# Neighbour aggregation in float32r: y kept as a high and a low part, with the row ring, one-hots and y staging buffers laid out anew

A Trainium2 kernel in raw Bass, reviewed for correctness before it was run.

## The reference

~~~python
import numpy as np
import jax
import jax.numpy as jnp
def _softmax(x, axis=-1):
    return jax.nn.softmax(x, axis=axis)
def _gelu(x):
    return jax.nn.gelu(x, approximate=True)
def _silu(x):
    return jax.nn.silu(x)
def _sigmoid(x):
    return jax.nn.sigmoid(x)
def _layernorm(x, axis=-1, eps=1e-05):
    m = jnp.mean(x, axis=axis, keepdims=True)
    v = jnp.var(x, axis=axis, keepdims=True)
    return (x - m) / jnp.sqrt(v + eps)
def _scatter_add(tgt, idx, src, axis=0):
    return tgt.at[idx].add(src)
def _segment_sum(src, seg, n):
    return jax.ops.segment_sum(src, seg, n)
kernel_name = 'mk_gnn_ffn_d1_gnn_r8_7a94a8'
def setup_inputs(seed: int=0):
    np.random.seed(seed)
    _w = jnp.asarray
    def _rec_inputs():
        import jax
        import jax.numpy as jnp
        _gk = jax.random.key(seed)
        x = -0.0003713 + 1 * jax.random.normal(jax.random.fold_in(_gk, 1), (6250, 256), jnp.float32)
        src = jax.random.randint(jax.random.fold_in(_gk, 2), (100000,), 0, 6250, jnp.int32)
        dst = jnp.minimum((6250 * jax.random.uniform(jax.random.fold_in(_gk, 3), (100000,)) ** 2.0).astype(jnp.int32), 49999)
        _o = jnp.argsort(dst, stable=True)
        src = src[_o]
        dst = dst[_o]
        return (x, src, dst)
    x, src, dst = _rec_inputs()
    def _L0_gnn_setup():
        import jax, jax.numpy as jnp
        import numpy as np
        N, E, D_IN, D_OUT = (6250, 200000, 256, 256)
        key = jax.random.key(seed)
        k1, k2, k3, k4, k5, k6 = jax.random.split(key, 6)
        x = jax.random.normal(k1, (N, D_IN), dtype=jnp.float32)
        edge_index = jax.random.randint(k2, (2, E), 0, N, dtype=jnp.int64)
        s = 1.0 / np.sqrt(D_IN)
        W1 = jax.random.uniform(k3, (D_OUT, D_IN), minval=-s, maxval=s, dtype=jnp.float32)
        b1 = jax.random.uniform(k4, (D_OUT,), minval=-s, maxval=s, dtype=jnp.float32)
        W2 = jax.random.uniform(k5, (D_OUT, D_IN), minval=-s, maxval=s, dtype=jnp.float32)
        b2 = jax.random.uniform(k6, (D_OUT,), minval=-s, maxval=s, dtype=jnp.float32)
        return {'x': x, 'W1': W1, 'b1': b1, 'W2': W2, 'b2': b2, 'edge_index': edge_index}
    _L0_gnn_all = _L0_gnn_setup()
    _L0_gnn_in = {k: v for k, v in _L0_gnn_all.items() if k in ('W1', 'b1', 'W2', 'b2')}
    del _L0_gnn_all
    def _L0_ffn_setup():
        import jax, jax.numpy as jnp
        import numpy as np
        B, S, D, H, E, K = (8, 1024, 256, 1024, 8, 2)
        key = jax.random.key(seed)
        ks = jax.random.split(key, 7)
        s_in = 1.0 / np.sqrt(D)
        s_hid = 1.0 / np.sqrt(H)
        return {'x': jax.random.normal(ks[0], (B, S, D), dtype=jnp.float32), 'Wg': jax.random.uniform(ks[1], (E, D), jnp.float32, -s_in, s_in), 'bg': jax.random.uniform(ks[2], (E,), jnp.float32, -s_in, s_in), 'W1': jax.random.uniform(ks[3], (E, H, D), jnp.float32, -s_in, s_in), 'b1': jax.random.uniform(ks[4], (E, H), jnp.float32, -s_in, s_in), 'W2': jax.random.uniform(ks[5], (E, D, H), jnp.float32, -s_hid, s_hid), 'b2': jax.random.uniform(ks[6], (E, D), jnp.float32, -s_hid, s_hid)}
    _L0_ffn_all = _L0_ffn_setup()
    _L0_ffn_in = {k: v for k, v in _L0_ffn_all.items() if k in ('Wg', 'bg', 'W1', 'b1', 'W2', 'b2')}
    del _L0_ffn_all
    return {'x': x, 'src': src, 'dst': dst, 'L0_gnn_W1': _L0_gnn_in['W1'], 'L0_gnn_b1': _L0_gnn_in['b1'], 'L0_gnn_W2': _L0_gnn_in['W2'], 'L0_gnn_b2': _L0_gnn_in['b2'], 'L0_ffn_Wg': _L0_ffn_in['Wg'], 'L0_ffn_bg': _L0_ffn_in['bg'], 'L0_ffn_W1': _L0_ffn_in['W1'], 'L0_ffn_b1': _L0_ffn_in['b1'], 'L0_ffn_W2': _L0_ffn_in['W2'], 'L0_ffn_b2': _L0_ffn_in['b2']}
def reference(x, src, dst, L0_gnn_W1, L0_gnn_b1, L0_gnn_W2, L0_gnn_b2, L0_ffn_Wg, L0_ffn_bg, L0_ffn_W1, L0_ffn_b1, L0_ffn_W2, L0_ffn_b2):
    import jax
    import jax.numpy as jnp
    def _L0_gnn_ref(x, W1, b1, W2, b2, edge_index):
        import jax, jax.numpy as jnp
        import numpy as np
        N, E, D_IN, D_OUT = (6250, 200000, 256, 256)
        dst = edge_index[0]
        nbr = edge_index[1]
        n = x.shape[0]
        agg = jax.ops.segment_sum(x[nbr], dst, num_segments=n)
        cnt = jax.ops.segment_sum(jnp.ones((nbr.shape[0],), x.dtype), dst, num_segments=n)
        mean = agg / jnp.maximum(cnt, 1.0)[:, None]
        return x @ W1.T + b1 + mean @ W2.T + b2
    def _L0_ffn_ref(x, Wg, bg, W1, b1, W2, b2):
        import jax, jax.numpy as jnp
        import numpy as np
        B, S, D, H, E, K = (8, 1024, 256, 1024, 8, 2)
        gate_scores = jnp.einsum('bsd,ed->bse', x, Wg) + bg
        topk_scores, topk_idx = jax.lax.top_k(gate_scores, K)
        topk_probs = jax.nn.softmax(topk_scores, axis=-1)
        combine = jnp.sum(topk_probs[..., None] * jax.nn.one_hot(topk_idx, E, dtype=x.dtype), axis=-2)
        out = jnp.zeros_like(x)
        for e in range(E):
            h = jax.nn.relu(jnp.einsum('bsd,hd->bsh', x, W1[e]) + b1[e])
            y = jnp.einsum('bsh,dh->bsd', h, W2[e]) + b2[e]
            out = out + combine[..., e:e + 1] * y
        return out
    edge_index = jnp.stack([src, dst])
    x = x + _L0_gnn_ref(_layernorm(x, axis=-1), L0_gnn_W1, L0_gnn_b1, L0_gnn_W2, L0_gnn_b2, edge_index)
    x = x + _L0_ffn_ref(_layernorm(x, axis=-1)[None], L0_ffn_Wg, L0_ffn_bg, L0_ffn_W1, L0_ffn_b1, L0_ffn_W2, L0_ffn_b2)[0]
    return x
_drawn_inputs = setup_inputs
def setup_inputs(seed=0):
    import zlib
    import numpy as np
    out = dict(_drawn_inputs(seed))
    spreads = {}
    factors = {'L0_ffn_b1': 6.405, 'L0_ffn_b2': 5.036}
    for name, (base, spread) in spreads.items():
        noise = np.random.default_rng([zlib.crc32(name.encode()), seed]).standard_normal(out[name].shape)
        drawn = base * np.exp(spread * noise) if base else spread * noise
        out[name] = jnp.asarray(drawn.astype(out[name].dtype))
    for name, factor in factors.items():
        out[name] = (out[name] * factor).astype(out[name].dtype)
    return out
~~~

## The kernel before

This version passed the check below.

Parts that the change does not touch are left out, as marked.

~~~python
from contextlib import ExitStack
import concourse.bass as bass
from concourse import mybir
ALU = mybir.AluOpType
ACT = mybir.ActivationFunctionType
AX = mybir.AxisListType
F32 = mybir.dt.float32
F16 = mybir.dt.float16
I32 = mybir.dt.int32
ENG = mybir.EngineType
P = 128
N = 6250
D = 256
DK = D // P
H = 1024
HB = H // P
E = 8
K = 2
EDGES = 100000
NT = -(-N // P)
TAIL = N - (NT - 1) * P
U = 7
NB = NT // U
NP = NT * P
W = D + 1
EPS = 1e-5
EP = 125
EC = EDGES // EP
COLS = [128, 176, 240, 256]
NG = len(COLS)
COL0 = [sum(COLS[:g]) for g in range(NG + 1)]
HALVES = 2
UNIT = HALVES * P
UNITS = [-(-EP * c // UNIT) for c in COLS]
UNIT0 = [sum(UNITS[:g]) for g in range(NG + 1)]
CH = [HALVES * u for u in UNITS]
SEGS = [-(-(u + NT - 1) // 8) * 8 for u in UNITS]
SEG0 = [sum(SEGS[:g]) for g in range(NG + 1)]
RUN = SEGS[0:NG - 1] + [UNITS[NG - 1] + NT - 1]
ALL = SEG0[NG - 1] + RUN[NG - 1]
CHMAX, UMAX, SMAX = max(CH), max(UNITS), max(SEGS)
COUNTS = 1023
assert SEG0[NG] <= COUNTS
RU = 8
BACK = 4
WIDE = 16
BW = NT + 1
TH = WIDE // 2 * BW
RT = [c // WIDE for c in COLS]
RT0 = [sum(RT[:g]) for g in range(NG + 1)]
OH0 = [2 * a for a in RT0]
PC = 8
BY_ACT = 4
FIRST_PLACED = (33, 50)
PT = [c // PC for c in COLS]
PT0 = [sum(PT[:g]) for g in range(NG + 1)]
OHB = 3
QUAD = 4
SEG_BANKS = (0, 1, 2, 3, 6, 7)
NPS = len(SEG_BANKS)
YB = 12
AHEAD = 10
BY_DVE = 4
LAG = 2
FAR = 4
PB = 3
# ... lines 67 to 69 left out
COUNT, START, RANK, WHERE, PLACE = zip(*(parts_of(n - 16) for n in SEGS[0:NG - 1]))
TABLE = [(r[1] + 6, r[1] + 10, r[1] + 14, n - 15, n - 11, n - 7) for r, n in zip(RANK, SEGS)]
SELF = (4, 118)
PAIRS = -(-NT // 2)
STEPS = 2 * PAIRS + 4
# ... lines 75 to 78 left out
FIRST = UNITS[NG - 1] - 3
DRAIN = FIRST + NT + 18
TINY = 1e-30
assert SELF[1] + 4 <= FIRST
UE = U * E
CHUNK = [0, 14, 35, 42, 49]
NCH = len(CHUNK) - 1
LATE = 35
TC = 7
RX = 3
NA = 10
RING3 = SEG0[NG - 1] + FIRST
RANKED = 32
LATE_BESIDE = {0: range(35, 37), 1: range(37, 42), 2: range(42, 47), 3: range(47, 49)}
TAKEN = (3, 8)
def bank_of(n):
    return SEG_BANKS[n % NPS] if n < RING3 else (n - RING3) % 3
def free_after(n):
    return n - NPS + 1 if n < RING3 else max(RING3, n - 3 + 1)
NOWHERE = 1 << 20
T = 128
TT = T // P
def most_blocks(n, buckets, size):
    return (n + buckets * (size - 1)) // size
TILES = most_blocks(K * N, E, T)
TILES += TILES % 2
SLOTS = TILES * T
SC = SLOTS // P
COLS_E = K * NT
TX = -(-COLS_E // TC)
FB = CHUNK[1]
COLS_A = K * FB
TA = COLS_A // TC
SB = SC - NA
assert NA * T + E * (T - 1) <= COLS_A * P and COLS_A % TC == 0 and NA % 2 == 0 and TT == 1
def scaled_before(g, c):
    return PT0[g] * PC + c - (PC - BY_ACT) * PT[0] if g else c // PC * BY_ACT + c % PC
class Count:
    def __init__(self):
        self.k = 0
    def value(self):
        return self.k
    def up(self):
        self.k += 1
        return self.k
def share(window, total, k):
    a, b = window
    if not a <= k < b:
        return range(0)
    return range(total * (k - a) // (b - a), total * (k - a + 1) // (b - a))
def gnn_moe(nc, x, xt, src, dst, gw1t, gw2t, gb1, gb2, wgt, bg, w1, b1, w2, b2, out):
    ytab = nc.dram_tensor("ytab", [NP, D], F32, kind="Internal").ap()
    xtab = nc.dram_tensor("xtab", [NP + 1, D], F32, kind="Internal").ap()
    ptab = nc.dram_tensor("ptab", [K * NP, 1], F32, kind="Internal").ap()
    xtab_a = nc.dram_tensor("xtab_a", [FB * P + 1, D], F32, kind="Internal").ap()
    ptab_a = nc.dram_tensor("ptab_a", [COLS_A * P, 1], F32, kind="Internal").ap()
    with ExitStack() as ctx:
        def sb(name, shape, dt=F32):
            return ctx.enter_context(nc.sbuf_tensor(name, shape, dt))
        def sem(name):
            return ctx.enter_context(nc.semaphore(name))
        bank = [ctx.enter_context(nc.psum_tensor(f"bank{i}", [P, 512], F32)) for i in range(8)]
        rank_a, rank_b = bank[4:6]
        placed, misc = rank_a, rank_b
        ident = sb("ident", [P, P])
        ones = sb("ones", [P, P])
        before = sb("before", [P, P])
        iota = sb("iota", [P, P + 1])
# ... lines 147 to 153 left out
        part = sb("part", [P, 3])
        node = sb("node", [P, NT, D])
        agg = sb("agg", [P, NT * W])
        agg3 = agg[:, :].rearrange("p (t w) -> p t w", w=W)
        xT = agg[:, 0:NT * D].rearrange("p (i k n) -> p i k n", i=NB, k=DK)
        xn = sb("xn", [P, U, D])
        total, less_mean, square = (sb(n, [P, NT]) for n in ("total", "less_mean", "square"))
        std = sb("std", [P, NT])
        rstd = sb("rstd", [P, NT])
        eps = sb("eps", [P, 1])
        rcnt = sb("rcnt", [P, NT])
        gw = sb("gw", [P, 2, DK, D])
        gb = sb("gb", [P, 2, D])
        gate_w = sb("gate_w", [P, DK, E])
        gate_b = sb("gate_b", [P, E])
        ROOM = 23100
        arena = sb("arena", [P, ROOM])
        room = [0]
        def take(n, dt=F32):
            a = room[0]
            room[0] += n
            assert room[0] <= ROOM
            v = arena[:, a:a + n]
            return v if dt is F32 else v.bitcast(dt)
        def take16(n):
            return take(-(-n // 2), F16)[:, 0:n]
        rows_flat = take(RU * HALVES * W)
        rows = rows_flat.rearrange("p (r h w) -> p r h w", h=HALVES, w=W)
        free_from = room[0]
        val1 = take(EC)
        blk2 = take16(2 * EC).rearrange("p (c r) -> p c r", r=2)
        val1_2 = take16(2 * COLS[0]).rearrange("p (c r) -> p c r", r=2)
        val2_2 = take16(2 * EC).rearrange("p (c r) -> p c r", r=2)
        shared = room[0]
        oh = [take16(2 * TH) for _ in range(OHB)]
        assert max(4 * CHMAX, 2 * TH) <= room[0] - shared
        val_c = arena[:, shared:shared + P * PC].bitcast(F16)
        excl = arena[:, shared:shared + 2 * TH]
        prod0 = take(2 + 2 * TH)
        prod = prod0[:, 2:2 + 2 * TH]
        ohq_c = prod[:, 0:P * PC // 2].bitcast(F16)
        ohc_c = xn.rearrange("p u d -> p (u d)")[:, 0:CHMAX * PC // 2].bitcast(F16)
        pos_i, pos_t = (prod[:, k * 256:(k + 1) * 256].bitcast(I32) for k in range(2))
        got = [arena[:, shared + k * CHMAX:shared + (k + 1) * CHMAX].bitcast(I32) for k in range(4)]
        s0 = take(2 + 2 * TH)
        pos = take(max(COLS))
        pos_cq = take16(4 * max(COLS)).rearrange("p (k c r) -> p k c r", k=2, r=2)
        shared = room[0]
        ohq = [a.rearrange("p (u q) -> p u q", u=PC) for a in (take16(P * PC), take16(P * PC), ohq_c)]
        val = [a.rearrange("p (u v q) -> p u v q", v=2, q=P) for a in (take16(2 * P * PC), take16(2 * P * PC), val_c)]
        ohc = [a.rearrange("p (u c) -> p u c", u=PC) for a in (take16(CHMAX * PC), take16(CHMAX * PC), ohc_c)]
        src_i, dst_i, tmp_i = (arena[:, shared + k * EC:shared + (k + 1) * EC].bitcast(I32) for k in range(3))
        assert shared + 3 * EC <= room[0]
        free_to = room[0]
        onehot16 = [take16(QUAD * HALVES * P).rearrange("p (k m) -> p k m", m=P) for _ in range(2)]
        onehot = [take(QUAD * HALVES * P).rearrange("p (k h m) -> p k h m", h=HALVES, m=P) for _ in range(2)]
        junk = [onehot[k // 8][:, k % 8 // 2, k % 2].bitcast(F16) for k in range(2 * U)]
        rowidx = [take(CHMAX, I32) for _ in range(2)]
        lane2 = [take16(SMAX * HALVES * 2).rearrange("p (k h r) -> p k h r", h=HALVES, r=2) for _ in range(2)]
        offs, slot = ([take(SMAX, I32) for _ in range(2)] for _ in range(2))
        need = [take(SMAX // 2, I32) for _ in range(2)]
        until = [take(UMAX, I32) for _ in range(2)]
        unit, low, high, picked = (take(SMAX) for _ in range(4))
        lane_of = arena[:, room[0]:room[0] + HALVES * SMAX].rearrange("p (k h) -> p k h", h=HALVES)
        unit_i, slot_t = take(SMAX, I32), take(SMAX, I32)
        lane1 = take(CHMAX)
        laneT = take(HALVES * P).rearrange("p (h q) -> p h q", h=HALVES)
        own_b, step_b = take(P), take(P)
        ge_seg, ge_unit = take(SMAX), take(UMAX)
        c3 = [take(3) for _ in range(2)]
        floor_i = take(2, I32)
        floor_f = take(2)
        edge_b = take(2)
        room[0] = 0
        take(4 * D)
        ybuf = take(YB * D).rearrange("p (u d) -> p u d", d=D)
        room[0] = 0
        hT = take(HB * T).rearrange("p (k n) -> p k n", k=HB)
        xgT = take(2 * DK * T).rearrange("p (b k n) -> p b k n", b=2, k=DK)
        ysb = take(2 * TT * D).rearrange("p (b n d) -> p b n d", b=2, n=TT)
        assert room[0] <= free_from
        room[0] = free_from
        XT = 4
        turned = take(XT * D).rearrange("p (r d) -> p r d", d=D)
        turned2 = turned.rearrange("p (b r) d -> p b (r d)", b=2).rearrange("p b (k n) -> p b k n", k=DK)
        junk2 = take16(2 * D).rearrange("p (r d) -> p r d", d=D)
        prodx_ge = take(max(NT * E, TILES * E // 2))
        score, prodx = (a.rearrange("p (t e) -> p t e", e=E) for a in (take(NT * E), prodx_ge[:, 0:NT * E]))
        sel = [take(NT * E).rearrange("p (t e) -> p t e", e=E) for _ in range(2)]
        both_of, incl_of = take(NT * E), take(NT * E)
        fresh_of = take16(NT * E)
        top = take(K * NT).rearrange("p (k t) -> p k t", k=K)
        ex, chosen = take(NT), take(NT)
# ... lines 247 to 285 left out
        FREED = -(-a // W)
        FREED_X = -(-(a + 2 * TT * D) // W)
        G = range(NG)
        s_const, s_tail0, s_clear, s_src, s_dst, s_w, s_w2t = (sem(n) for n in (
            "consts", "tail_zeroed", "sums_cleared", "src_in", "dst_in", "weights_in", "w2t_in"))
        s_x = [sem(f"x_in{i}") for i in range(NB)]
        s_sumx, s_lm, s_lma, s_sqx, s_std, s_rstd = (sem(n) for n in ("summed", "less_mean", "less_mean_by_act", "squared", "std", "rstd"))
        s_w2s, s_w2c = sem("w2_summed"), sem("w2_centred")
        s_mm, s_y = (sem(n) for n in ("linear_done", "y_copied"))
        s_xt = [sem(f"xt_in{i}") for i in range(NB)]
        s_yst = [sem(f"y_stored{b}") for b in range(3)]
        s_ones = sem("row_ones")
        s_v = sem("vector_steps")
        s_oho, s_ohf, s_s0 = (sem(n) for n in (
            "block_onehots", "block_onehots_used", "starts_ready"))
# ... lines 301 to 341 left out
        def out_bank(j, b):
            return bank[7] if isinstance(j, int) and j < NA else bank[5 + b]
        def loaded(eng, table, a, n, top_value):
            _, at = nc.values_load_multi_w_load_instructions(
                table[0:1, a:a + n], engines=[eng], min_val=0, max_val=top_value,
# ... lines 347 to 349 left out
        @block.sync
        def _(sp):
            sp.dma_start(src_i[0:EP, :], src.rearrange("(p c) -> p c", p=EP)).then_inc(s_src, 16)
            sp.dma_start(dst_i[0:EP, :], dst.rearrange("(p c) -> p c", p=EP)).then_inc(s_dst, 16)
            def store_y(j):
                n = min(4, NT - 4 * j)
                sp.wait_ge(s_y, 4 * j + n)
                b = j % 3
                sp.dma_start(y_v[:, 4 * j:4 * j + n, :], ybuf[:, 4 * b:4 * b + n, :]).then_inc(s_yst[b], 16)
            for i in range(NB):
                full = U if i < NB - 1 else U - 1
                sp.dma_start(node[:, i * U:i * U + full, :], x_v[:, i * U:i * U + full, :]).then_inc(s_x[i], 16)
                if i == 0:
                    sp.dma_start(gw[:, 1], gw2t.rearrange("(k p) n -> p k n", p=P)).then_inc(s_w2t, 16)
                if i == NB - 1:
                    sp.wait_ge(s_tail0, 2)
                last = min((i + 1) * U * P, N) - i * U * P
                sp.dma_start(xT[:, i, :, 0:last], xt_cols[:, :, i * U * P:i * U * P + last]).then_inc(s_xt[i], 16)
                if i == NB - 1:
# ... lines 369 to 393 left out
            for v in range(UNIT0[NG]):
                sp.wait_ge(s_row[v % RU], 16 * HALVES * (v // RU + 1))
                sp.sem_inc(s_units)
                if v >= BACK:
# ... lines 398 to 404 left out
            def weights(j, b, first):
# ... lines 406 to 412 left out
                sp.dma_start(w1b[:, b].rearrange("p k h -> p (k h)"),
                             w1[bass.ds(e, 1)].rearrange("e p n -> (e p) n"), cond=new).then_inc(s_w1[b], 16)
                sp.dma_start(b1b[:, b], b1[bass.ds(e, 1)].rearrange("e p n -> (e p) n"), cond=new).then_inc(s_w1[b], 16)
                if not first:
                    sp.wait_ge(s_fo, j - 1)
                    sp.sem_inc(s_pass)
                sp.dma_start(w2b[:, b].rearrange("p k d -> p (k d)"),
                             w2[bass.ds(e, 1)].rearrange("e p n -> (e p) n"), cond=new).then_inc(s_w2[b], 16)
                sp.dma_start(b2b[:, b], b2[bass.ds(e, 1), :].to_broadcast([P, D]), cond=new).then_inc(s_w2[b], 16)
            for j in range(NA):
                weights(j, j % 2, j < 2)
# ... lines 424 to 442 left out
        def _(pool):
# ... lines 444 to 473 left out
            def cleared(i):
                at = slice(i * U, (i + 1) * U)
                pool.wait_ge(s_mm, min((i + 1) * U + 1, NT))
                pool.memset(agg3[:, at, 0:D], 0.0).then_inc(s_clear, 1)
                pool.memset(agg3[:, at, D:W], TINY).then_inc(s_clear, 1)
            for i in range(BY_DVE):
                means(i)
            for i in range(NB):
                cleared(i)
            for b in range(3):
                pool.wait_ge(s_yst[b], 16 * (5 if b == 0 else 4))
            pool.memset(rows[:, :, :, D:W], 1.0).then_inc(s_ones, 1)
            for g in G:
                pool.wait_ge(s_rowtab, g + 1)
                for k in range(UNITS[g]):
                    v = UNIT0[g] + k
                    if v >= RU:
                        pool.wait_ge(s_free, v - RU + 1)
                    for h in range(HALVES):
                        c = HALVES * k + h
                        pool.indirect_dma_start(out=rows[:, v % RU, h, 0:D], out_offset=None, in_=ytab[:, :],
                                                in_offset=bass.IndirectOffsetOnAxis(ap=rowidx[g % 2][:, c:c + 1], axis=0)).then_inc(s_row[v % RU], 16)
            for u in range(U):
                pool.wait_ge(s_xa[u], 16 * (FB // U))
            pool.wait_ge(s_h, FREED_X)
            def fetch(j, b, wait):
                pool.wait_ge(s_gst, j + 1)
# ... lines 501 to 504 left out
                for n in range(TT):
                    pool.indirect_dma_start(out=xg[:, b, n, :], out_offset=None, in_=table[:, :],
                                            in_offset=bass.IndirectOffsetOnAxis(ap=gstage[:, b, n:n + 1], axis=0)).then_inc(s_g2[b], 16)
            def fetch_weights(j, b):
                table = ptab_a if isinstance(j, int) and j < NA else ptab
                pool.wait_ge(s_pst, j + 1)
                pool.sem_inc(s_pass)
                for n in range(TT):
                    pool.indirect_dma_start(out=weight[:, b, n:n + 1], out_offset=None, in_=table[:, :],
                                            in_offset=bass.IndirectOffsetOnAxis(ap=pstage[:, b, n:n + 1], axis=0)).then_inc(s_pg[b], 16)
            def deliver(j, b, landed):
                pool.wait_ge(s_sst, j + 1)
# ... lines 517 to 557 left out
        def _(act):
            act.wait_ge(s_const, 5)
            def mean(t):
                if t % U == 0:
                    act.wait_ge(s_x[t // U], 16 if t // U < NB - 1 else 32)
                act.activation(junk[U + t % U], row_of(t), ACT.Copy, scale=-1.0 / D, accum_out=less_mean[:, t:t + 1]).then_inc(s_lma, 1)
            def squares(t):
                if t >= BY_DVE * U:
                    act.wait_ge(s_lma, t + 1 - BY_DVE * U)
                elif t % U == 0:
                    act.wait_ge(s_lm, t // U + 1)
                act.activation(junk[t % U], row_of(t), ACT.Square, bias=less_mean[:, t:t + 1], accum_out=square[:, t:t + 1]).then_inc(s_sqx, 1)
            def roots(i):
                act.wait_ge(s_sqx, (i + 1) * U)
                at = slice(i * U, (i + 1) * U)
                act.activation(std[:, at], square[:, at], ACT.Sqrt, bias=eps[:, 0:1], scale=1.0 / D).then_inc(s_std, 1)
            def keep_y(t):
                act.wait_ge(s_mm, t + 1)
                if t >= YB:
                    act.wait_ge(s_yst[t // 4 % 3], 16 * (t // YB))
                if t % U == 0:
                    act.wait_ge(s_rstd, t // U + 1)
                act.activation(ybuf[:, t % YB, :], bank[t % 4][:, 0:D], ACT.Copy, scale=rstd[:, t:t + 1]).then_inc(s_y, 1)
            def spread(t):
                if BY_DVE * U <= t + 2 < NT:
                    mean(t + 2)
                squares(t)
                if t % U == U - 1:
                    roots(t // U)
            def scaled_column(g, c):
# ... lines 588 to 593 left out
                at = slice(COL0[g] + c, COL0[g] + c + 1)
                act.activation(val[j % PB][0:EP, u, 0, :], ohq[j % PB][0:EP, u, :], ACT.Copy, scale=val1[0:EP, at]).then_inc(s_va, 1)
            for t in range(AHEAD):
                spread(t)
            for t in range(NT + 1):
                if t + AHEAD < NT:
                    spread(t + AHEAD)
                if t < NT:
                    keep_y(t)
                for c in share(FIRST_PLACED, COLS[0], t + 1):
                    if c % PC < BY_ACT:
                        scaled_column(0, c)
            def lanes_widened(q):
                act.wait_ge(s_oh16, q + 1)
                if q >= 2:
                    act.wait_ge(s_agg, QUAD * (q - 1))
                act.activation(onehot[q % 2].rearrange("p k h m -> p (k h) m"), onehot16[q % 2], ACT.Copy).then_inc(s_oh, 1)
            def turned_in(p):
                if p >= 2:
                    act.wait_ge(s_mm1, p - 1)
                first = 2 * p * P
                n = min(2 * P, N - first)
                act.dma_start(turned2[:, p % 2, :, 0:n], xt_cols[:, :, first:first + n]).then_inc(s_xT1[p % 2], 16)
            def moment(t):
                act.wait_ge(s_h, t + 1)
                act.activation(less_mean[:, t:t + 1], total[:, t:t + 1], ACT.Copy, scale=-1.0 / D).then_inc(s_nm2, 1)
            def spread_h(t):
                act.wait_ge(s_nm2, t + 1)
# ... lines 622 to 624 left out
            def roots_h(i):
                act.wait_ge(s_sq2, (i + 1) * U)
                at = slice(i * U, (i + 1) * U)
                act.activation(std[:, at], square[:, at], ACT.Sqrt, bias=eps[:, 0:1], scale=1.0 / D).then_inc(s_std2, 1)
            def turn_h(t):
                act.wait_ge(s_tr2, t + 1)
                if t >= XT:
                    act.wait_ge(s_gate, t - XT + 1)
                act.activation(turned[:, t % XT, :], bank[4 + t % 2][:, 0:D], ACT.Copy).then_inc(s_xT2, 1)
            def normed(t):
                i, u = t // U, t % U
                act.wait_ge(s_rs2, i + 1)
                if i > 0:
                    act.wait_ge(s_xst[u], 16 * i)
                    act.wait_ge(s_xa[u], 16 * min(i, FB // U))
                act.activation(xn[:, u, :], row_of(t), ACT.Identity, bias=less_mean_scaled[:, t:t + 1], scale=rstd[:, t:t + 1]).then_inc(s_xn2, 1)
            def stored(t):
                act.wait_ge(s_xn2, t + 1)
# ... lines 643 to 652 left out
            def tail(r):
# ... lines 654 to 670 left out
                if r == RANKED + 6:
                    act.wait_ge(s_pT, 1)
                    act.activation(prob_rows[0:COLS_A, :], bank[3][0:COLS_A, 0:P], ACT.Copy).then_inc(s_prow, 1)
                if r == RANKED + 7:
                    act.wait_ge(s_prow, 1)
# ... lines 676 to 686 left out
            def token_rows(j):
                act.wait_ge(s_qx, j + 1)
                if j >= RX:
                    act.wait_ge(s_px, j - RX + 1)
                act.activation(ohqv[j % RX][:, 0:TC], ohqx[j % RX][:, 0:TC], ACT.Copy, scale=part[:, 2:3]).then_inc(s_qv, 1)
            def gstaging(j, b, wait):
                if wait:
                    act.wait_ge(s_ft, j - 1)
                act.activation(gstage[:, b], gidx[:, bass.ds(j * TT, TT)], ACT.Copy).then_inc(s_gst, 1)
            def pstaging(j, b, half):
                if half is not None:
                    act.wait_ge(s_pg[b], 16 * TT * half)
                act.activation(pstage[:, b], pidx[:, bass.ds(j * TT, TT)], ACT.Copy).then_inc(s_pst, 1)
            lanes_widened(0)
            for g in G:
                for k in range(RUN[g]):
                    q = (SEG0[g] + k) // QUAD + 1
                    if k % QUAD == 0 and q < SEG0[NG] // QUAD:
                        lanes_widened(q)
                    if g < 3:
# ... lines 707 to 720 left out
            def sstaging(j, b, half):
                if half is not None:
                    act.wait_ge(s_sc2[b], half * 16 * TT)
                act.activation(sstage[:, b], oidx[:, bass.ds(j * TT, TT)], ACT.Copy).then_inc(s_sst, 1)
            tail(51)
            tail(52)
            gstaging(2, 0, True)
            for j in range(NA):
# ... lines 729 to 733 left out
                if j == 4:
                    act.wait_ge(s_pT, 2)
                    act.wait_ge(s_ptab, 16)
                    act.activation(prob_rows[0:COLS_E, :], bank[4][0:COLS_E, 0:P], ACT.Copy).then_inc(s_prow, 1)
                sstaging(j, b, j // 2 if j >= 2 else None)
                if j + 3 < NA:
# ... lines 740 to 769 left out
        def _(pe):
# ... lines 771 to 836 left out
            def lanes_picked(s):
                pe.wait_ge(s_laneT, s + 1)
                for h in range(HALVES):
                    mm = pe.matmul(misc[:, h * SMAX:h * SMAX + SEGS[s]], laneT[0:UNITS[s], h, :], picked[0:UNITS[s], 0:SEGS[s]], start=True, stop=True, skip_group_check=True)
                mm.then_inc(s_e8, 1)
            def y_part(t):
                i, u = divmod(t, U)
                if t == 0:
                    pe.wait_ge(s_w2c, 1)
                if u == 0:
                    pe.wait_ge(s_xt[i], 16)
                if t >= 4:
                    pe.wait_ge(s_y, t - 3)
                for k in range(DK):
                    mm = pe.matmul(bank[t % 4][:, 0:D], xT[:, i, k, u * P:(u + 1) * P], gw[:, 1, k, :],
                                   start=(k == 0), stop=(k == DK - 1))
                mm.then_inc(s_mm, 1)
            pe.wait_ge(s_w2t, 16)
            for k in range(DK):
                mm = pe.matmul(bank[3][:, 0:D], ones[:, :], gw[:, 1, k, :], start=(k == 0), stop=(k == DK - 1))
            mm.then_inc(s_w2s, 1)
            for t in range(RT[0]):
                count_tile(0, t)
            for t in range(NT + 1):
                if t < NT:
                    y_part(t)
                for r in share((8, 32), RT[0] + 1, t):
                    rank_part(0, r)
                if t == 33:
                    segment_blocks(0)
                if t == 36:
                    segment_bounds(0)
                for c in share(FIRST_PLACED, COLS[0], t):
                    place(0, c)
            lanes_turned(0)
            lanes_picked(0)
            pe.wait_ge(s_ones, 1)
            pe.wait_ge(s_y, NT)
            def self_part(t):
                if t % 2 == 0 and t >= 4:
                    p = t // 2 - 2
                    if p == 0:
                        pe.wait_ge(s_w1c, 2)
                    pe.wait_ge(s_xT1[p % 2], 16 * (p // 2 + 1))
# ... lines 881 to 973 left out
            for g in G:
                for k in range(RUN[g]):
                    n = SEG0[g] + k
                    if k == 0:
                        pe.wait_ge(s_tab, g + 1)
                        pe.sem_inc(s_pass)
                    if k % 16 == 0:
                        m = min(16, SEGS[g] - k)
                        at = loaded(ENG.PE, slot[g % 2], k, m, (RU - 1) * HALVES * W)
                        upto = [n_units & COUNTS for n_units in loaded(ENG.PE, need[g % 2], k // 2, m // 2, UNIT0[NG])]
                    if k % QUAD == 0:
                        pe.wait_ge(s_oh, n // QUAD + 1)
                    if k % 2 == 0:
                        pe.wait_ge(s_units, upto[k % 16 // 2])
                    if n >= NPS:
                        pe.wait_ge(s_sum, free_after(n))
                    pair = rows_flat[:, bass.ds(at[k % 16], HALVES * W)]
                    for h in range(HALVES):
                        mm = pe.matmul(bank[bank_of(n)][:, 0:W], onehot[n // QUAD % 2][:, n % QUAD, h, :], pair[:, h * W:(h + 1) * W],
                                       start=(h == 0), stop=(h == HALVES - 1))
                    mm.then_inc(s_agg, 1)
                    if k >= FAR:
                        placed_beside(g, k - FAR)
                    if k >= LAG:
                        beside(g, k - LAG)
                for k in range(RUN[g] - LAG, RUN[g]):
# ... lines 1000 to 1074 left out
        def _(v):
            n_v = Count()
            def step(ins):
                ins.then_inc(s_v, 1)
                v.wait_ge(s_v, n_v.up())
            def begun(ins):
                ins.then_inc(s_v, 1)
                n_v.up()
            def settle():
                v.wait_ge(s_v, n_v.value())
            def pairs(a, u, n):
                return a.rearrange("p (u a) r -> p u a r", a=1).to_broadcast([EP, u, n // 2, 2])
# ... lines 1087 to 1097 left out
            def starts(s):
                v.wait_ge(s_ohf, OH0[s] + RT[s])
                settle()
                for half, b in enumerate((rank_a, rank_b)):
# ... lines 1102 to 1127 left out
            def positions(s):
                C = COLS[s]
# ... lines 1130 to 1170 left out
            def segment_units(s):
# ... lines 1172 to 1176 left out
                begun(v.scalar_tensor_tensor(out=until[b][0:1, 0:UNITS[s]], in0=misc[0:1, SMAX:SMAX + UNITS[s]], scalar=float(SEG0[s]),
                                             in1=iota_c[0:1, 0:UNITS[s]], op0=ALU.add, op1=ALU.add))
                step(v.tensor_tensor(unit[:, 0:n], iota_c[:, 1:n + 1], misc[:, 0:n], ALU.subtract))
                v.sem_inc(s_unit)
                begun(v.tensor_scalar(picked[0:UNITS[s], 0:n], unit[0:UNITS[s], 0:n], float(last), part[0:UNITS[s], 0:1], ALU.min, ALU.is_equal))
                step(v.tensor_scalar(unit_i[0:1, 0:n], unit[0:1, 0:n], float(last), float(UNIT0[s]), ALU.min, ALU.add))
                begun(v.tensor_scalar(need[b][0:1, 0:n // 2], unit_i[0:1, 0:n].rearrange("p (j a) -> p j a", a=2)[:, :, 1], 1, None, ALU.add))
                step(v.tensor_scalar(slot_t[0:1, 0:n], unit_i[0:1, 0:n], RU - 1, None, ALU.bitwise_and))
                begun(v.tensor_scalar(slot[b][0:1, 0:n], slot_t[0:1, 0:n], HALVES * W, None, ALU.mult))
            def segment_bounds(s):
                n = SEGS[s]
                v.wait_ge(s_e3, s + 1)
                begun(v.scalar_tensor_tensor(out=low[:, 0:n], in0=unit[:, 0:n], scalar=-float(UNIT), in1=misc[:, 0:n], op0=ALU.mult, op1=ALU.add))
                step(v.scalar_tensor_tensor(out=high[:, 0:n], in0=unit[:, 0:n], scalar=-float(UNIT), in1=misc[:, SMAX:SMAX + n], op0=ALU.mult, op1=ALU.add))
                v.sem_inc(s_low)
# ... lines 1192 to 1206 left out
            def lanes_kept(s):
                v.wait_ge(s_e6, s + 1)
                v.tensor_copy(laneT[0:UNITS[s]].rearrange("p h q -> p (h q)"), misc[0:UNITS[s], 0:HALVES * P]).then_inc(s_laneT, 1)
            def lanes_of(s):
                n = SEGS[s]
                v.wait_ge(s_e8, s + 1)
                at = [lane_of[:, 0:n, h] for h in range(HALVES)]
                def doubled(a):
                    return a.rearrange("p (k r) -> p k r", r=1).to_broadcast([P, n, 2])
                for h in range(HALVES):
                    begun(v.scalar_tensor_tensor(out=at[h], in0=low[:, 0:n], scalar=part[:, h:h + 1], in1=misc[:, h * SMAX:h * SMAX + n],
                                                 op0=ALU.is_le, op1=ALU.mult))
                settle()
                for h in range(HALVES):
                    begun(v.scalar_tensor_tensor(out=lane2[s % 2][:, 0:n, h, :], in0=doubled(high[:, 0:n]), scalar=part[:, h:h + 1],
                                                 in1=doubled(at[h]), op0=ALU.is_gt, op1=ALU.mult))
                settle()
                v.sem_inc(s_tab)
            def sums(i):
                v.wait_ge(s_x[i], 16 if i < NB - 1 else 32)
                at = slice(i * U, (i + 1) * U)
                v.tensor_reduce(total[:, at], node[:, at, :], AX.X, ALU.add).then_inc(s_sumx, 1)
            def reciprocals(i):
                v.wait_ge(s_std, i + 1)
                v.reciprocal(rstd[:, i * U:(i + 1) * U], std[:, i * U:(i + 1) * U]).then_inc(s_rstd, 1)
            s_, d_, t_ = src_i[0:EP, :], dst_i[0:EP, :], tmp_i[0:EP, :]
            def twice(a, at):
                return a[:, at].rearrange("p (c r) -> p c r", r=1).to_broadcast([EP, at.stop - at.start, 2])
            first, rest = slice(0, COLS[0]), slice(COLS[0], EC)
# ... lines 1236 to 1253 left out
            v.wait_ge(s_dst, 16)
            step(v.tensor_scalar(s_, d_, 7, 7, ALU.bitwise_and, ALU.logical_shift_left))
            step(v.tensor_tensor(val2_2[0:EP], twice(t_, slice(0, EC)), twice(s_, slice(0, EC)), ALU.add))
            sums(3)
            reciprocals(1)
            for t in range(RT[0] + 1):
                rank_slot(0, t)
                if t == 0:
                    step(v.tensor_scalar(t_, d_, 3, None, ALU.logical_shift_right))
                    step(v.tensor_scalar(val1[0:EP, :], t_, 1.0, None, ALU.add))
                    begun(v.tensor_copy(val1_2[0:EP], twice(val1[0:EP, :], first)))
                if t in (2, 4, 7):
                    reciprocals(2 + (2, 4, 7).index(t))
            positions(0)
            segment_steps(0)
            settle()
            reciprocals(5)
            for i in range(PT[0]):
                place_tile(0, i)
                if i == 1:
                    segment_units(0)
                if i == 6:
                    reciprocals(6)
                if i == 5:
                    segment_bounds(0)
            rows_listed(0)
            lanes_kept(0)
            lanes_of(0)
            v.wait_ge(s_w, 16 * 7)
            begun(v.tensor_tensor(gb[:, 0], gb[:, 0], gb[:, 1], ALU.add))
            def lane_onehots(q):
                g = max(g for g in G if SEG0[g] <= q * QUAD)
                k = q * QUAD - SEG0[g]
                if q >= 2:
                    v.wait_ge(s_oh, q - 1)
                m = QUAD * HALVES
                v.tensor_tensor(onehot16[q % 2].rearrange("p k (m r) -> p k m r", r=2),
                                lanes16[:, :].rearrange("p (a m r) -> p a m r", a=1, r=2).to_broadcast([P, m, P // 2, 2]),
                                lane2[g % 2][:, k:k + QUAD].rearrange("p k h (a r) -> p (k h) a r", a=1).to_broadcast([P, m, P // 2, 2]),
                                ALU.is_equal).then_inc(s_oh16, 1)
            def centred_weights():
# ... lines 1295 to 1325 left out
            def spread_out(i):
                at = slice(i * U, (i + 1) * U)
                v.wait_ge(s_std2, i + 1)
                step(v.reciprocal(rstd[:, at], std[:, at]))
                v.tensor_tensor(less_mean_scaled[:, at], less_mean[:, at], rstd[:, at], ALU.mult).then_inc(s_rs2, 1)
            def each_expert(a, n):
                return a.rearrange("p (n a) -> p n a", a=1).to_broadcast([P, n, E])
# ... lines 1333 to 1414 left out
            def first_tiles(n):
                at = slice(0, FB)
                if n == 0:
                    v.tensor_tensor(top[:, 1, at], top[:, 1, at], top[:, 0, at], ALU.subtract).then_inc(s_dif, 1)
                if n == 2:
                    v.wait_ge(s_exp, 1)
# ... lines 1421 to 1508 left out
            for g in G:
                for k in range(RUN[g]):
# ... lines 1511 to 1518 left out
                    a = agg[:, bass.ds(at[k % 16], W)]
                    v.tensor_tensor(a, a, bank[bank_of(n)][:, 0:W], ALU.add).then_inc(s_sum, 1)
                    beside(g, k)
            def totals_read():
# ... lines 1523 to 1613 left out
def kernel(**inputs):
# ... lines 1615 to 1630 left out
    args = [nc.dram_tensor(f"in_{k}", v.shape, mybir.dt.from_np(v.dtype), kind="ExternalInput").ap() for k, v in arrays.items()]
    o = nc.dram_tensor("out_0", (N, D), F32, kind="ExternalOutput").ap()
# ... lines 1633 to 1636 left out
~~~

## The change

The aggregation matmuls move from float32 to float32r operands. To keep the precision, each y row is stored as two float32r halves: ScalarE writes the rounded high part, and VectorE writes the remainder as the low part. The row ring becomes `[low | high | 1 1]` with four units instead of eight, and each segment half runs two matmuls that add both parts and the count into one bank. The y staging buffers now lie over the row ring and the one-hots, and VectorE's new remainder steps are spread between its ranking and placing work.

~~~diff
--- before.py
+++ after.py
@@ -5,8 +5,9 @@
 ACT = mybir.ActivationFunctionType
 AX = mybir.AxisListType
 F32 = mybir.dt.float32
 F16 = mybir.dt.float16
+F32R = mybir.dt.float32r
 I32 = mybir.dt.int32
 ENG = mybir.EngineType
 P = 128
 N = 6250
@@ -22,8 +23,9 @@
 U = 7
 NB = NT // U
 NP = NT * P
 W = D + 1
+WP = 2 * D + 2
 EPS = 1e-5
 EP = 125
 EC = EDGES // EP
 COLS = [128, 176, 240, 256]
@@ -40,10 +42,10 @@
 ALL = SEG0[NG - 1] + RUN[NG - 1]
 CHMAX, UMAX, SMAX = max(CH), max(UNITS), max(SEGS)
 COUNTS = 1023
 assert SEG0[NG] <= COUNTS
-RU = 8
-BACK = 4
+RU = 4
+BACK = 2
 WIDE = 16
 BW = NT + 1
 TH = WIDE // 2 * BW
 RT = [c // WIDE for c in COLS]
@@ -126,9 +128,9 @@
     if not a <= k < b:
         return range(0)
     return range(total * (k - a) // (b - a), total * (k - a + 1) // (b - a))
 def gnn_moe(nc, x, xt, src, dst, gw1t, gw2t, gb1, gb2, wgt, bg, w1, b1, w2, b2, out):
-    ytab = nc.dram_tensor("ytab", [NP, D], F32, kind="Internal").ap()
+    ytab = nc.dram_tensor("ytab", [NP, 2 * D], F32, kind="Internal").ap()
     xtab = nc.dram_tensor("xtab", [NP + 1, D], F32, kind="Internal").ap()
     ptab = nc.dram_tensor("ptab", [K * NP, 1], F32, kind="Internal").ap()
     xtab_a = nc.dram_tensor("xtab_a", [FB * P + 1, D], F32, kind="Internal").ap()
     ptab_a = nc.dram_tensor("ptab_a", [COLS_A * P, 1], F32, kind="Internal").ap()
@@ -165,9 +167,15 @@
         gw = sb("gw", [P, 2, DK, D])
         gb = sb("gb", [P, 2, D])
         gate_w = sb("gate_w", [P, DK, E])
         gate_b = sb("gate_b", [P, E])
-        ROOM = 23100
+        rows_flat = sb("rows", [P, RU * HALVES * WP], F32R)
+        rows = rows_flat[:, :].rearrange("p (r h w) -> p r h w", h=HALVES, w=WP)
+        onehot_flat = sb("onehot", [P, 2 * QUAD * HALVES * P], F32R)
+        onehot = onehot_flat[:, :].rearrange("p (b k h m) -> p b k h m", b=2, h=HALVES, m=P)
+        ybuf = [a[:, 0:4 * 2 * D].rearrange("p (u s d) -> p u s d", s=2, d=D)
+                for a in (rows_flat[:, 0:4 * 2 * D], rows_flat[:, 4 * 2 * D:8 * 2 * D], onehot_flat)]
+        ROOM = 16940
         arena = sb("arena", [P, ROOM])
         room = [0]
         def take(n, dt=F32):
             a = room[0]
@@ -176,10 +184,8 @@
             v = arena[:, a:a + n]
             return v if dt is F32 else v.bitcast(dt)
         def take16(n):
             return take(-(-n // 2), F16)[:, 0:n]
-        rows_flat = take(RU * HALVES * W)
-        rows = rows_flat.rearrange("p (r h w) -> p r h w", h=HALVES, w=W)
         free_from = room[0]
         val1 = take(EC)
         blk2 = take16(2 * EC).rearrange("p (c r) -> p c r", r=2)
         val1_2 = take16(2 * COLS[0]).rearrange("p (c r) -> p c r", r=2)
@@ -205,12 +211,11 @@
         src_i, dst_i, tmp_i = (arena[:, shared + k * EC:shared + (k + 1) * EC].bitcast(I32) for k in range(3))
         assert shared + 3 * EC <= room[0]
         free_to = room[0]
         onehot16 = [take16(QUAD * HALVES * P).rearrange("p (k m) -> p k m", m=P) for _ in range(2)]
-        onehot = [take(QUAD * HALVES * P).rearrange("p (k h m) -> p k h m", h=HALVES, m=P) for _ in range(2)]
-        junk = [onehot[k // 8][:, k % 8 // 2, k % 2].bitcast(F16) for k in range(2 * U)]
         rowidx = [take(CHMAX, I32) for _ in range(2)]
         lane2 = [take16(SMAX * HALVES * 2).rearrange("p (k h r) -> p k h r", h=HALVES, r=2) for _ in range(2)]
+        used_to = room[0]
         offs, slot = ([take(SMAX, I32) for _ in range(2)] for _ in range(2))
         need = [take(SMAX // 2, I32) for _ in range(2)]
         until = [take(UMAX, I32) for _ in range(2)]
         unit, low, high, picked = (take(SMAX) for _ in range(4))
@@ -223,16 +228,16 @@
         c3 = [take(3) for _ in range(2)]
         floor_i = take(2, I32)
         floor_f = take(2)
         edge_b = take(2)
-        room[0] = 0
-        take(4 * D)
-        ybuf = take(YB * D).rearrange("p (u d) -> p u d", d=D)
-        room[0] = 0
+        room[0] = free_to
+        junk = [take16(D) for _ in range(2 * U)]
+        assert room[0] <= used_to
+        room[0] = free_to
         hT = take(HB * T).rearrange("p (k n) -> p k n", k=HB)
         xgT = take(2 * DK * T).rearrange("p (b k n) -> p b k n", b=2, k=DK)
         ysb = take(2 * TT * D).rearrange("p (b n d) -> p b n d", b=2, n=TT)
-        assert room[0] <= free_from
+        assert room[0] <= used_to
         room[0] = free_from
         XT = 4
         turned = take(XT * D).rearrange("p (r d) -> p r d", d=D)
         turned2 = turned.rearrange("p (b r) d -> p b (r d)", b=2).rearrange("p b (k n) -> p b k n", k=DK)
@@ -290,9 +295,9 @@
             "consts", "tail_zeroed", "sums_cleared", "src_in", "dst_in", "weights_in", "w2t_in"))
         s_x = [sem(f"x_in{i}") for i in range(NB)]
         s_sumx, s_lm, s_lma, s_sqx, s_std, s_rstd = (sem(n) for n in ("summed", "less_mean", "less_mean_by_act", "squared", "std", "rstd"))
         s_w2s, s_w2c = sem("w2_summed"), sem("w2_centred")
-        s_mm, s_y = (sem(n) for n in ("linear_done", "y_copied"))
+        s_mm, s_y, s_ylow = (sem(n) for n in ("linear_done", "y_high_kept", "y_low_kept"))
         s_xt = [sem(f"xt_in{i}") for i in range(NB)]
         s_yst = [sem(f"y_stored{b}") for b in range(3)]
         s_ones = sem("row_ones")
         s_v = sem("vector_steps")
@@ -352,11 +357,12 @@
             sp.dma_start(src_i[0:EP, :], src.rearrange("(p c) -> p c", p=EP)).then_inc(s_src, 16)
             sp.dma_start(dst_i[0:EP, :], dst.rearrange("(p c) -> p c", p=EP)).then_inc(s_dst, 16)
             def store_y(j):
                 n = min(4, NT - 4 * j)
-                sp.wait_ge(s_y, 4 * j + n)
+                sp.wait_ge(s_ylow, 4 * j + n)
                 b = j % 3
-                sp.dma_start(y_v[:, 4 * j:4 * j + n, :], ybuf[:, 4 * b:4 * b + n, :]).then_inc(s_yst[b], 16)
+                sp.dma_start(y_v[:, 4 * j:4 * j + n, :],
+                             ybuf[b][:, 0:n].rearrange("p u s d -> p u (s d)").bitcast(F32)).then_inc(s_yst[b], 16)
             for i in range(NB):
                 full = U if i < NB - 1 else U - 1
                 sp.dma_start(node[:, i * U:i * U + full, :], x_v[:, i * U:i * U + full, :]).then_inc(s_x[i], 16)
                 if i == 0:
@@ -481,18 +487,18 @@
             for i in range(NB):
                 cleared(i)
             for b in range(3):
                 pool.wait_ge(s_yst[b], 16 * (5 if b == 0 else 4))
-            pool.memset(rows[:, :, :, D:W], 1.0).then_inc(s_ones, 1)
+            pool.memset(rows[:, :, :, 2 * D:WP].bitcast(F32), 1.0).then_inc(s_ones, 1)
             for g in G:
                 pool.wait_ge(s_rowtab, g + 1)
                 for k in range(UNITS[g]):
                     v = UNIT0[g] + k
                     if v >= RU:
                         pool.wait_ge(s_free, v - RU + 1)
                     for h in range(HALVES):
                         c = HALVES * k + h
-                        pool.indirect_dma_start(out=rows[:, v % RU, h, 0:D], out_offset=None, in_=ytab[:, :],
+                        pool.indirect_dma_start(out=rows[:, v % RU, h, 0:2 * D].bitcast(F32), out_offset=None, in_=ytab[:, :],
                                                 in_offset=bass.IndirectOffsetOnAxis(ap=rowidx[g % 2][:, c:c + 1], axis=0)).then_inc(s_row[v % RU], 16)
             for u in range(U):
                 pool.wait_ge(s_xa[u], 16 * (FB // U))
             pool.wait_ge(s_h, FREED_X)
@@ -576,9 +582,9 @@
                 if t >= YB:
                     act.wait_ge(s_yst[t // 4 % 3], 16 * (t // YB))
                 if t % U == 0:
                     act.wait_ge(s_rstd, t // U + 1)
-                act.activation(ybuf[:, t % YB, :], bank[t % 4][:, 0:D], ACT.Copy, scale=rstd[:, t:t + 1]).then_inc(s_y, 1)
+                act.activation(ybuf[t // 4 % 3][:, t % 4, 1], bank[t % 4][:, 0:D], ACT.Copy, scale=rstd[:, t:t + 1]).then_inc(s_y, 1)
             def spread(t):
                 if BY_DVE * U <= t + 2 < NT:
                     mean(t + 2)
                 squares(t)
@@ -606,9 +612,9 @@
             def lanes_widened(q):
                 act.wait_ge(s_oh16, q + 1)
                 if q >= 2:
                     act.wait_ge(s_agg, QUAD * (q - 1))
-                act.activation(onehot[q % 2].rearrange("p k h m -> p (k h) m"), onehot16[q % 2], ACT.Copy).then_inc(s_oh, 1)
+                act.activation(onehot[:, q % 2].rearrange("p k h m -> p (k h) m"), onehot16[q % 2], ACT.Copy).then_inc(s_oh, 1)
             def turned_in(p):
                 if p >= 2:
                     act.wait_ge(s_mm1, p - 1)
                 first = 2 * p * P
@@ -696,8 +702,9 @@
             def pstaging(j, b, half):
                 if half is not None:
                     act.wait_ge(s_pg[b], 16 * TT * half)
                 act.activation(pstage[:, b], pidx[:, bass.ds(j * TT, TT)], ACT.Copy).then_inc(s_pst, 1)
+            act.wait_ge(s_yst[2], 16 * 4)
             lanes_widened(0)
             for g in G:
                 for k in range(RUN[g]):
                     q = (SEG0[g] + k) // QUAD + 1
@@ -845,9 +852,9 @@
                     pe.wait_ge(s_w2c, 1)
                 if u == 0:
                     pe.wait_ge(s_xt[i], 16)
                 if t >= 4:
-                    pe.wait_ge(s_y, t - 3)
+                    pe.wait_ge(s_ylow, t - 3)
                 for k in range(DK):
                     mm = pe.matmul(bank[t % 4][:, 0:D], xT[:, i, k, u * P:(u + 1) * P], gw[:, 1, k, :],
                                    start=(k == 0), stop=(k == DK - 1))
                 mm.then_inc(s_mm, 1)
@@ -870,9 +877,9 @@
                     place(0, c)
             lanes_turned(0)
             lanes_picked(0)
             pe.wait_ge(s_ones, 1)
-            pe.wait_ge(s_y, NT)
+            pe.wait_ge(s_ylow, NT)
             def self_part(t):
                 if t % 2 == 0 and t >= 4:
                     p = t // 2 - 2
                     if p == 0:
@@ -978,20 +985,21 @@
                         pe.wait_ge(s_tab, g + 1)
                         pe.sem_inc(s_pass)
                     if k % 16 == 0:
                         m = min(16, SEGS[g] - k)
-                        at = loaded(ENG.PE, slot[g % 2], k, m, (RU - 1) * HALVES * W)
+                        at = loaded(ENG.PE, slot[g % 2], k, m, (RU - 1) * HALVES * WP)
                         upto = [n_units & COUNTS for n_units in loaded(ENG.PE, need[g % 2], k // 2, m // 2, UNIT0[NG])]
                     if k % QUAD == 0:
                         pe.wait_ge(s_oh, n // QUAD + 1)
                     if k % 2 == 0:
                         pe.wait_ge(s_units, upto[k % 16 // 2])
                     if n >= NPS:
                         pe.wait_ge(s_sum, free_after(n))
-                    pair = rows_flat[:, bass.ds(at[k % 16], HALVES * W)]
+                    pair = rows_flat[:, bass.ds(at[k % 16], HALVES * WP)]
                     for h in range(HALVES):
-                        mm = pe.matmul(bank[bank_of(n)][:, 0:W], onehot[n // QUAD % 2][:, n % QUAD, h, :], pair[:, h * W:(h + 1) * W],
-                                       start=(h == 0), stop=(h == HALVES - 1))
+                        lanes, a = onehot[:, n // QUAD % 2, n % QUAD, h, :], h * WP
+                        pe.matmul(bank[bank_of(n)][:, 0:WP - D], lanes, pair[:, a + D:a + WP], start=(h == 0), stop=False)
+                        mm = pe.matmul(bank[bank_of(n)][:, 0:D], lanes, pair[:, a:a + D], start=False, stop=(h == HALVES - 1))
                     mm.then_inc(s_agg, 1)
                     if k >= FAR:
                         placed_beside(g, k - FAR)
                     if k >= LAG:
@@ -1181,9 +1189,9 @@
                 begun(v.tensor_scalar(picked[0:UNITS[s], 0:n], unit[0:UNITS[s], 0:n], float(last), part[0:UNITS[s], 0:1], ALU.min, ALU.is_equal))
                 step(v.tensor_scalar(unit_i[0:1, 0:n], unit[0:1, 0:n], float(last), float(UNIT0[s]), ALU.min, ALU.add))
                 begun(v.tensor_scalar(need[b][0:1, 0:n // 2], unit_i[0:1, 0:n].rearrange("p (j a) -> p j a", a=2)[:, :, 1], 1, None, ALU.add))
                 step(v.tensor_scalar(slot_t[0:1, 0:n], unit_i[0:1, 0:n], RU - 1, None, ALU.bitwise_and))
-                begun(v.tensor_scalar(slot[b][0:1, 0:n], slot_t[0:1, 0:n], HALVES * W, None, ALU.mult))
+                begun(v.tensor_scalar(slot[b][0:1, 0:n], slot_t[0:1, 0:n], HALVES * WP, None, ALU.mult))
             def segment_bounds(s):
                 n = SEGS[s]
                 v.wait_ge(s_e3, s + 1)
                 begun(v.scalar_tensor_tensor(out=low[:, 0:n], in0=unit[:, 0:n], scalar=-float(UNIT), in1=misc[:, 0:n], op0=ALU.mult, op1=ALU.add))
@@ -1225,8 +1233,17 @@
             def sums(i):
                 v.wait_ge(s_x[i], 16 if i < NB - 1 else 32)
                 at = slice(i * U, (i + 1) * U)
                 v.tensor_reduce(total[:, at], node[:, at, :], AX.X, ALU.add).then_inc(s_sumx, 1)
+            low_kept = Count()
+            def keep_y_low(t):
+                v.wait_ge(s_y, t + 1)
+                v.scalar_tensor_tensor(out=ybuf[t // 4 % 3][:, t % 4, 0], in0=bank[t % 4][:, 0:D], scalar=rstd[:, t:t + 1],
+                                       in1=ybuf[t // 4 % 3][:, t % 4, 1].bitcast(F32), op0=ALU.mult, op1=ALU.subtract).then_inc(s_ylow, 1)
+            def keep_y_low_to(t):
+                while low_kept.value() < min(t, NT):
+                    keep_y_low(low_kept.value())
+                    low_kept.up()
             def reciprocals(i):
                 v.wait_ge(s_std, i + 1)
                 v.reciprocal(rstd[:, i * U:(i + 1) * U], std[:, i * U:(i + 1) * U]).then_inc(s_rstd, 1)
             s_, d_, t_ = src_i[0:EP, :], dst_i[0:EP, :], tmp_i[0:EP, :]
@@ -1256,8 +1273,9 @@
             step(v.tensor_tensor(val2_2[0:EP], twice(t_, slice(0, EC)), twice(s_, slice(0, EC)), ALU.add))
             sums(3)
             reciprocals(1)
             for t in range(RT[0] + 1):
+                keep_y_low_to(4 + 24 * t // (RT[0] + 1))
                 rank_slot(0, t)
                 if t == 0:
                     step(v.tensor_scalar(t_, d_, 3, None, ALU.logical_shift_right))
                     step(v.tensor_scalar(val1[0:EP, :], t_, 1.0, None, ALU.add))
@@ -1268,15 +1286,17 @@
             segment_steps(0)
             settle()
             reciprocals(5)
             for i in range(PT[0]):
+                keep_y_low_to(FIRST_PLACED[0] - 3 + i)
                 place_tile(0, i)
                 if i == 1:
                     segment_units(0)
                 if i == 6:
                     reciprocals(6)
                 if i == 5:
                     segment_bounds(0)
+            keep_y_low_to(NT)
             rows_listed(0)
             lanes_kept(0)
             lanes_of(0)
             v.wait_ge(s_w, 16 * 7)
~~~

## The check

The check is the build for the chip, then a run in the instruction-level simulator with its race detector on. The run must end, and the outputs must be finite and agree with the reference within bounds. The ways it can end:

A. it passes
B. a data race: two accesses to the same memory (SBUF, PSUM or DRAM) that nothing orders, a PSUM bank conflict among them
C. a semaphore race: a wait that different increments can meet, or an increment or clear that is not ordered with a wait and can change what the wait sees
D. deadlock or hang: instructions wait on each other for ever, whether the build finds the cycle, the simulator stops, or the run times out
E. NaN or inf turns up in an output or on the way
F. wrong values: finite, but they differ from the reference by more than the check allows
G. a read of memory that was never written or still holds another tile's data, or an access out of bounds
H. the build refuses the kernel: no space, an operand or instruction that the hardware rules do not allow, or a check of the builder such as low-precision accumulation
I. the chip stops the program with an error

## The review, before the run

**Space and layout.** The arena shrinks by 6160 words. `rows` takes 4·2·514 = 4112 words and `onehot` takes 2048, so the total is unchanged. `junk` needs 1792 words and `hT`, `xgT`, `ysb` need 2048. The span from `free_to` to `used_to` is 1024+500+704 = 2228, so both asserts hold.

**ybuf over rows and onehot.** There are 13 stores, split 5/4/4 over the three buffers. Pool waits for 80/64/64 on `s_yst` before the memset and the gathers. ScalarE has the new `act.wait_ge(s_yst[2], 16 * 4)` before `lanes_widened(0)`. Both reuses are ordered.

**junk over onehot16, rowidx, lane2.** VectorE first writes these after `keep_y_low_to(NT)`. That waits for `s_y` = 49, which follows all of ScalarE's `spread` work. Safe.

**PSUM banks 0–3.** ScalarE reads, then VectorE reads after `s_y`, then PE overwrites after `s_ylow`. The reads are serialised and the order is transitive. `rstd` reaches VectorE through `s_rstd` and `s_y`.

**Row ring.** With `RU`=4 and `BACK`=2, pool at unit v needs unit v−4 freed. By the visible pattern, SP frees it at its step v−2. The mask `RU - 1`, the stride `HALVES * WP` and the load limit 3·1028 agree.

**dtypes.** The DMAs and the memset use `.bitcast(F32)` on the float32r tiles. This avoids the cast that the Trainium skill's DMA page restricts to the GpSimd queue. Column counts 258 and 256 fit one bank.

**Accumulation.** The first matmul starts columns 0:258 and the last stops 0:256. The Trainium skill's PSUM page says the stop flag has no effect on the data. A group checker could still object to the count column, which no matmul with a stop writes. The high/low arithmetic itself looks sound.

**Order of work between VectorE and PE: least trusted.** PE now runs `pe.wait_ge(s_ylow, t - 3)` before each y tile. Only VectorE raises `s_ylow`, in program order, between its ranking slots.

PE issues the rank matmuls inside the same loop, after `y_part(t)`, by `share((8, 32), RT[0] + 1, t)`. With 9 items over 24 steps, item r falls at step 7 + ceil(24(r+1)/9). For r = 0..8 that is t = 10, 13, 15, 18, 21, 23, 26, 29, 31. The `s_ylow` needed to get there is 7, 10, 12, 15, 18, 20, 23, 26, 28.

VectorE runs `keep_y_low_to(4 + 24 * t // (RT[0] + 1))` before `rank_slot(0, t)`. That gives 4, 6, 9, 12, 14, 17, 20, 22, 25 for t = 0..8.

The body of `rank_slot` is not shown. Nine slots for eight tiles suggest that slot t drains tile t−1 from `rank_a`/`rank_b`. Slot 1 would then need `rank_part(0, 0)`, which follows `y_part(10)` and needs `s_ylow` ≥ 7. VectorE has raised only 6. PE waits for the seventh low part while VectorE waits for the rank.

A looser lag inside the slots does not save it. Tile 7 must be drained before `positions(0)` ends, and VectorE has made only 25 low parts by then. The next call, `keep_y_low_to(FIRST_PLACED[0] - 3 + i)`, comes after `positions(0)`. Tile 7 can come no earlier than `rank_part(0, 7)`, behind `y_part(29)`, which needs 26. The old code waited on `s_y`, which ScalarE raised independently of ranking, so this cycle is new.

The floor on the VectorE side meets a ceiling on the PE side, so it falls one short at every slot that is not a multiple of three.

**Placing phase.** VectorE reaches 30+i. `segment_units(0)` needs 30 at i=1 and has 31. `segment_bounds(0)` needs 33 at i=5 and has 35. The three-deep ring leaves further slack. In program order each `reciprocals` call comes before the low parts that need it.

Chances: A 13%, B 3%, C 1%, D 73%, E 1%, F 2%, G 2%, H 5%, I 0%.

Forecast: D

## The result

The version deadlocked.

~~~text
DeadlockException: Deadlock detected!
simulate(): machine quiescent with 61 timeline(s) still parked — deadlock:
  core 0 I-10206: parked on DeviceAcquire { device: Engine { engine: PE, component: WAIT_STAGE }, role: OTHER, parts: DeviceParts { mask: 65535, mode: 0 } }
  core 0 I-10206: parked on SemWait { wait: SyncWait { sync_type: semaphore, id: 124, ant_name: Some("y_low_kept"), wait_mode: sem_ge_imm, wait_value: Some(7), wait_reg: None }, receive_overhead_ns: 29 }
  core 0 I-10207: parked on DeviceAcquire { device: Engine { engine: PE, component: WAIT_STAGE }, role: OTHER, parts: DeviceParts { mask: 65535, mode: 0 } }
  core 0 I-10209: parked on DeviceAcquire { device: Engine { engine: PE, component: WAIT_STAGE }, role: OTHER, parts: DeviceParts { mask: 65535, mode: 0 } }
  core 0 I-10210: parked on DeviceAcquire { device: Engine { engine: PE, component: WAIT_STAGE }, role: OTHER, parts: DeviceParts { mask: 65535, mode: 0 } }
  core 0 I-10211: parked on DeviceAcquire { device: Engine { engine: PE, component: WAIT_STAGE }, role: OTHER, parts: DeviceParts { mask: 65535, mode: 0 } }
  core 0 I-10212: parked on DeviceAcquire { device: Engine { engine: PE, component: WAIT_STAGE }, role: OTHER, parts: DeviceParts { mask: 65535, mode: 0 } }
  core 0 I-10213: parked on DeviceAcquire { device: Engine { engine: PE, component: WAIT_STAGE }, role: OTHER, parts: DeviceParts { mask: 65535, mode: 0 } }
  core 0 I-10215: parked on DeviceAcquire { device: Engine { engine: PE, component: WAIT_STAGE }, role: OTHER, parts: DeviceParts { mask: 65535, mode: 0 } }
  core 0 I-10218: parked on DeviceAcquire { device: Engine { engine: PE, component: ISSUE_QUEUE }, role: OTHER, parts: DeviceParts { mask: 65535, mode: 0 } }
  core 0 I-33849: parked on SemWait { wait: SyncWait { sync_type: semaphore, id: 140, ant_name: Some("ranks_a"), wait_mode: sem_ge_imm, wait_value: Some(1), wait_reg: None }, receive_overhead_ns: 7 }
  core 0 I-33850: parked on DeviceAcquire { device: Engine { engine: DVE, component: WAIT_STAGE }, role: OTHER, parts: DeviceParts { mask: 65535, mode: 0 } }
  core 0 I-33852: parked on DeviceAcquire { device: Engine { engine: DVE, component: WAIT_STAGE }, role: OTHER, parts: DeviceParts { mask: 65535, mode: 0 } }
  core 0 I-33854: parked on DeviceAcquire { device: Engine { engine: DVE, component: WAIT_STAGE }, role: OTHER, parts: DeviceParts { mask: 65535, mode: 0 } }
  core 0 I-4053: parked on SemWait { wait: SyncWait { sync_type: semaphore, id: 122, ant_name: Some("linear_done"), wait_mode: sem_ge_imm, wait_value: Some(15), wait_reg: None }, receive_overhead_ns: 35 }
[cut]
~~~

## The repair

A later version passed the same check. Against the failing version:

~~~diff
--- before.py
+++ after.py
@@ -1268,19 +1268,19 @@
             sums(2)
             step(v.tensor_copy(blk2[0:EP, rest, :], twice(t_, rest)))
             step(v.tensor_scalar(t_, s_, P - 1, None, ALU.bitwise_and))
             v.wait_ge(s_dst, 16)
             step(v.tensor_scalar(s_, d_, 7, 7, ALU.bitwise_and, ALU.logical_shift_left))
             step(v.tensor_tensor(val2_2[0:EP], twice(t_, slice(0, EC)), twice(s_, slice(0, EC)), ALU.add))
             sums(3)
             reciprocals(1)
             for t in range(RT[0] + 1):
-                keep_y_low_to(4 + 24 * t // (RT[0] + 1))
+                keep_y_low_to(5 - (-24 * t // (RT[0] + 1)))
                 rank_slot(0, t)
                 if t == 0:
                     step(v.tensor_scalar(t_, d_, 3, None, ALU.logical_shift_right))
                     step(v.tensor_scalar(val1[0:EP, :], t_, 1.0, None, ALU.add))
                     begun(v.tensor_copy(val1_2[0:EP], twice(val1[0:EP, :], first)))
                 if t in (2, 4, 7):
                     reciprocals(2 + (2, 4, 7).index(t))
             positions(0)
             segment_steps(0)
~~~

## Why

**The new wait.** From t = 4 on, PE used to start tile t of the linear part after `pe.wait_ge(s_y, t - 3)`, which ScalarE satisfied. The change makes it `pe.wait_ge(s_ylow, t - 3)`. Only `keep_y_low` on VectorE raises `s_ylow`, and VectorE calls it in batches between its ranking slots:

`keep_y_low_to(4 + 24 * t // (RT[0] + 1))`, then `rank_slot(0, t)`.

`RT[0] + 1` is 9, so the batches reach 4, 6, 9, 12, 14, 17, 20, 22, 25 for t = 0..8.

**Code order on PE.** Each trip runs `y_part(t)` and then the rank parts that `share((8, 32), RT[0] + 1, t)` gives. The share is empty up to t = 9. At t = 10 it is `range(9*2//24, 9*3//24)`, that is r = 0. So `rank_part(0, 0)` stands behind `y_part(10)`, whose wait is `s_ylow` ≥ 7.

**Code order on VectorE.** Trip t = 1 raises the count to 6 and enters `rank_slot(0, 1)`. The seventh low part is issued only by the call in trip t = 2, behind that slot.

**The message fits.** PE is parked on `y_low_kept` with value 7, which is `y_part(10)`. PE has passed `y_part(9)`, which needs 6, so the count is exactly 6 and VectorE is inside `rank_slot(0, 1)`. The wait on `ranks_a` ≥ 1, with DVE instructions queued behind it, is that slot's. PE waits for the seventh low part behind the slot, and the slot waits for a rank behind `y_part(10)`.

The parked `linear_done` ≥ 15 is a consequence. The engine is not printed, but the value is that of Pool's `cleared(1)`, min(2·7+1, 49). Only ten y tiles were finished.

**The general shortfall.** Rank part r = t−1 stands behind `y_part(7 + ceil(24t/9))`, which needs 4 + ceil(24t/9) low parts. VectorE offers 4 + floor(24t/9). The offer is one short unless t is a multiple of 3.

**The repair.** It changes one line, to `keep_y_low_to(5 - (-24 * t // (RT[0] + 1)))`. Python's floor of a negative number makes this 5 + ceil(24t/9): 5, 8, 11, 13, 16, 19, 21, 24, 27. At t = 1 there are 8, PE passes `y_part(10)` and runs `rank_part(0, 0)`, and the slot can go on.

Raising the count does not create the opposite wait. The last low part asked for at slot t needs `y_part(4 + ceil(24t/9))`, three trips before `rank_part(0, t-1)`. The repair removes the cycle itself and does not merely quiet the check. The rest of the change, including the float32r split and the new buffer layout, is unaltered and passed with it.

**What is deduced and what is open.** The bodies of `rank_slot` and `rank_part` are not printed. The repaired run bounds where the first `ranks_a` increment sits: with 8 low parts in slot 1, PE cannot pass `y_part(12)`, which needs 9. Between `y_part(10)` and there, the only ranking step is `rank_part(0, 0)`.

The same lag of one in later slots is not proven, because the run stopped at the first. A bare ceiling, 4 + ceil(24t/9), would meet the ranking slots' need by the same count, but not the 27 low parts that `reciprocals(5)` needs; not run.

## On a chip

It would hang on a chip too, because both waits are ordinary semaphore waits, VectorE instructions and matmuls run in program order, and neither engine can reach the instruction that raises the other's semaphore. The Trainium skill's page "Debugging Trainium Hangs" lists an unsatisfiable set of semaphore waits as a cause of kernel hangs, with the execute ending in a timeout. No chip run is shown.

## The review in hindsight

The review forecast D with the right cycle. The deciding step was putting the two engines' schedules side by side: "Slot 1 would then need `rank_part(0, 0)`, which follows `y_part(10)` and needs `s_ylow` ≥ 7. VectorE has raised only 6." Those are the trip and the value at which the run stopped. The lag between slot and rank part was inferred from nine slots for eight tiles, and the review marked it as an inference.

Two sentences are loose. "The old code waited on `s_y`, which ScalarE raised independently of ranking" is too strong: `keep_y` waits for `s_rstd`, and VectorE raises some of it in the `reciprocals` calls between slots. That older tie came once per seven tiles and had room to spare, whereas the new one binds every tile from the fifth on.

"The three-deep ring leaves further slack" does not say which ring. The `PB = 3` ring of placing operands may be meant; the body of `place_tile` is not printed. The y staging ring, also three buffers deep, adds a wait to `keep_y`. PE's slack against the low parts comes from the four banks, through `t - 3`. Neither sentence affects the forecast.

## What to carry to other kernels

When a producer of one engine's wait moves to an engine that also waits on the first, write both program orders as tables: the count each step needs and the count raised by then. Check every trip. Two interleavings that both use integer division need their rounding compared, since, with equal rates and offsets, a floor on the supplying side against a ceiling on the consuming side is one short at every uneven trip. After raising the supply, check the opposite direction as well, that the extra work does not itself wait for something behind the blocked step.
